# A change to a kernel

A Trainium2 kernel in raw Bass. Each change is traced through the code before it is run; then its result is given, and at the end why.

## The inputs

From the reference program:

~~~python
kernel_name = 'mk_prb_d1_jaxref_r8_b3a478'
_drawn_inputs = setup_inputs
def setup_inputs(seed: int=0):
    np.random.seed(seed)
    _w = jnp.asarray
    def _L0_attn_setup():
        import jax, jax.numpy as jnp
        import numpy as np
        B, N, D_MODEL, H, D_HEAD = (1, 256, 128, 16, 64)
        A0, A1, LIM = (1.0, 1.0, 1.0)
        def _fastmax_causal_p1(q, k, v):
            qn = jnp.max(jnp.linalg.norm(q, axis=-1), axis=-1)[..., None, None]
            kn = jnp.max(jnp.linalg.norm(k, axis=-1), axis=-1)[..., None, None]
            q = LIM * q / qn
            k = LIM * k / kn
            n = q.shape[2]
            kv = jnp.cumsum(k[..., :, None] * v[..., None, :], axis=2)
            num = A0 * jnp.cumsum(v, axis=2) + A1 * jnp.einsum('bhnd,bhnde->bhne', q, kv)
            ksum = jnp.cumsum(k, axis=2)
            den = A0 * jnp.arange(1, n + 1, dtype=q.dtype) + A1 * jnp.einsum('bhnd,bhnd->bhn', q, ksum)
            return num / den[..., None]
        key = jax.random.key(seed)
        ks = jax.random.split(key, 6)
        s = 1.0 / np.sqrt(D_MODEL).astype(np.float32)
        return {'X': jax.random.normal(ks[0], (B, N, D_MODEL), jnp.float32), 'Wq': jax.random.normal(ks[1], (H * D_HEAD, D_MODEL), jnp.float32) * s, 'Wk': jax.random.normal(ks[2], (H * D_HEAD, D_MODEL), jnp.float32) * s, 'Wv': jax.random.normal(ks[3], (H * D_HEAD, D_MODEL), jnp.float32) * s, 'Wo': jax.random.normal(ks[4], (D_MODEL, H * D_HEAD), jnp.float32) * s, 'bo': jnp.zeros((D_MODEL,), jnp.float32)}
    _L0_attn_in = _L0_attn_setup()
    def _L0_ffn_setup():
        import jax, jax.numpy as jnp
        import numpy as np
        NUM_EXPERTS = 8
        TOP_K = 2
        B, T, D, F = (4, 256, 128, 352)
        key = jax.random.key(seed)
        ks = jax.random.split(key, 5)
        return {'x': jax.random.normal(ks[0], (B, T, D), dtype=jnp.float32), 'router_w': jax.random.normal(ks[1], (D, NUM_EXPERTS), dtype=jnp.float32) * 0.02, 'gate_proj': jax.random.normal(ks[2], (NUM_EXPERTS, D, F), dtype=jnp.float32) * 0.02, 'up_proj': jax.random.normal(ks[3], (NUM_EXPERTS, D, F), dtype=jnp.float32) * 0.02, 'down_proj': jax.random.normal(ks[4], (NUM_EXPERTS, F, D), dtype=jnp.float32) * 0.02}
    _L0_ffn_in = _L0_ffn_setup()
    _d = {'L0_attn_X': _L0_attn_in['X'], 'L0_attn_Wq': _L0_attn_in['Wq'], 'L0_attn_Wk': _L0_attn_in['Wk'], 'L0_attn_Wv': _L0_attn_in['Wv'], 'L0_attn_Wo': _L0_attn_in['Wo'], 'L0_attn_bo': _L0_attn_in['bo'], 'L0_ffn_router_w': _L0_ffn_in['router_w'], 'L0_ffn_gate_proj': _L0_ffn_in['gate_proj'], 'L0_ffn_up_proj': _L0_ffn_in['up_proj'], 'L0_ffn_down_proj': _L0_ffn_in['down_proj']}
    _x0 = _d['L0_attn_X']
    _d['L0_attn_X'] = jax.random.normal(jax.random.fold_in(jax.random.key(seed), 1), (8, 1024, 128), dtype=_x0.dtype)
    del _x0
    return _d
def setup_inputs(seed=0):
    import zlib
    import numpy as np
    out = dict(_drawn_inputs(seed))
    spreads = {'L0_attn_bo': (0.0, 0.42)}
    factors = {'L0_ffn_router_w': 8.0,
     'L0_ffn_gate_proj': 8.0,
     'L0_ffn_up_proj': 8.0,
     'L0_ffn_down_proj': 8.0,
     'L0_attn_Wq': 8.0,
     'L0_attn_Wk': 8.0}
    for name, (base, spread) in spreads.items():
        noise = np.random.default_rng([zlib.crc32(name.encode()), seed]).standard_normal(out[name].shape)
        drawn = base * np.exp(spread * noise) if base else spread * noise
        out[name] = jnp.asarray(drawn.astype(out[name].dtype))
    for name, factor in factors.items():
        out[name] = (out[name] * factor).astype(out[name].dtype)
    return out
~~~

## The kernel

This version passes the check below. Parts that the changes do not touch are left out, as marked.

~~~python
import numpy as np
import concourse.bass as bass
from concourse import mybir
from contextlib import ExitStack
B, N, D = 8, 1024, 128
H, DH = 16, 64
E, F = 8, 352
P = 128
C = B * N // P
CB = N // P
HP = H // 2
NCP = CB // 2
SUB = 2 * CB
V1 = DH + 1
K2 = 2
TILES = K2 * C + E
TAIL = 10
CAP = B * N + P
SLOTS = E * CAP + TAIL * P
ROW = D + 4
DST, WGT = D, D + 1
SPARE = E + TAIL
RT = 8
OB = 4
FT = 3
# ... lines 26 to 31 stand in the diff
    i32 = mybir.dt.int32
    ALU, ACT, AX = mybir.AluOpType, mybir.ActivationFunctionType, mybir.AxisListType
    xs_d = nc.dram_tensor("sorted_tokens", (SLOTS, ROW), f32, kind="Internal").ap()
    ys_d = nc.dram_tensor("expert_rows", (K2 * B * N + SPARE * P, D), f32, kind="Internal").ap()
    ctx = ExitStack()
    with ctx:
        at = [nc.sbuf_base]
        def place(name, shape, dt=f32, size=4):
            n = size
            for d in shape[1:]:
                n *= d
            t = nc.alloc_sbuf_tensor_at(name, shape, dt, offset=at[0])
            at[0] += -(-n // 32) * 32
            return t
        at[0] = -(-at[0] // 32) * 32
        xa = place("xa", [P, C, D])
        ident = place("ident", [P, P])
# ... lines 49 to 51 left out
        before, ones = place("before", [P, P], bf16, 2), place("ones", [P, P], bf16, 2)
# ... lines 53 to 61 left out
        iop, dump = place("iop", [P, 1]), place("dump", [P, RT], i32)
# ... lines 63 to 83 left out
        VC = place("VC", [P, 2, HP, V1], bf16, 2)
# ... lines 85 to 89 left out
        xTh, xTl = place("xTh", [P, NCP, 2, P], f32r), place("xTl", [P, NCP, 2, P], f32r)
# ... lines 91 to 112 left out
        assert at[0] <= over_x
        at[0] = over_x
# ... lines 115 to 121 stand in the diff
        aT = place("aT", [P, 2, FT, P])
        yt = place("yt", [P, RT, D])
# ... lines 124 to 129 left out
        blank = place("blank", [P, TAIL, ROW])
# ... lines 131 to 142 left out
        blank2 = place("blank2", [P, E, ROW])
        at[0] = shared
        er = place("er", [P, OB, K2, CB, D])
        ot = place("ot", [P, OB, CB, D])
        end4 = at[0]
        assert max(end_att, end4) <= nc.sbuf_usable_end, (end_att, end4, nc.sbuf_usable_end)
        bank = [ctx.enter_context(nc.psum_tensor(f"bank{n}", [P, 512], f32)) for n in range(NB)]
        sems = {}
# ... lines 151 to 163 stand in the diff
        e_xh, e_xs, e_L, e_f, e_sq, e_mx, e_xsr, e_vcf, e_vc, e_R, e_c, e_rk, e_kn, e_A, e_st, e_rd, e_num, e_v, e_nT, e_y = (
            sem(f"e_{n}") for n in ("xh", "xs", "L", "f", "sq", "mx", "xsr", "vcf", "vc", "R", "c", "rk", "kn", "A", "st",
                                    "rd", "num", "v", "nT", "y"))
        e_n1 = sem("e_n1")
        s_mx, s_croot, s_mm, s_exp, s_rows = sem("s_mx"), sem("s_croot"), sem("s_mm"), sem("s_exp"), sem("s_rows")
        e_q0, e_q, r_slot, r_pad = sem("e_q0"), sem("e_q"), sem("r_slot"), sem("r_pad")
        c_m = [sem("c_m0"), sem("c_m1")]
        c_out = [[sem(f"c_out{k}{s}") for s in range(2)] for k in range(K2)]
        s_blank = sem("s_blank")
# ... lines 173 to 192 stand in the diff
            return slice(DH * n, DH * n + DH)
        def rank_at(b):
            return 3 if b < B - 1 else 1
        def uses_x(G):
            return [("x", G)]
# ... lines 198 to 209 left out
        def uses_D(g):
            return [("D", g, t, hg) for hg in range(2) for t in range(1 if g % CB == CB - 1 else 2)]
# ... lines 212 to 215 left out
        def psum_order():
            for j in range(2):
                yield from uses_x(j)
            for j in range(NCP):
                yield from uses_fills(j, 0)
# ... lines 221 to 227 stand in the diff
                yield from uses_fills(j, 1)
                yield from uses_norm(j, 0)
            yield from uses_V(0)
            yield from uses_norm(3, 1)
            yield from uses_V(1)
# ... lines 233 to 237 left out
            for g in range(C):
                b, c = g // CB, g % CB
                G, more = NCP * (b + 1) + c // 2, b < B - 1
# ... lines 241 to 243 left out
                if c == CB - 1 and more:
# ... lines 245 to 247 left out
                    yield from uses_norm(G, 1)
                    yield ("O", g - 1)
                    yield from uses_T(g)
                    yield ("C", b + 1)
                    yield from uses_D(g + 1)
# ... lines 253 to 270 stand in the diff
                    yield from uses_S(g + 1)
                if c < CB - 2:
                    yield from uses_S(g + 2)
                if c == rank_at(b):
                    yield ("R", b)
                if more:
                    if c > 0:
                        yield from uses_norm(G - 1 + c % 2, 1 - c % 2)
# ... lines 279 to 284 stand in the diff
        AT = {job: n for n, job in enumerate(JOBS)}
        def pbank(*job):
            return bank[AT[job] % NB]
        def st_no(b, c, t, hg):
            return (4 * CB - 2) * b + 4 * c + 2 * t + hg + 1
        FREED = {
# ... lines 291 to 299 left out
            "D": lambda g, t, hg: (e_st, st_no(g // CB, g % CB, t, hg)),
            "N": lambda g, hg, par: (e_num, 4 * g + 2 * hg + par + 1),
# ... lines 302 to 307 stand in the diff
            if n >= 0:
                s, v = FREED[JOBS[n][0]](*JOBS[n][1:])
                pe.wait_ge(s, v)
        block = ctx.enter_context(nc.Block())
        @block.sync
        def _(sp):
            sp.dma_start(xa[:, 0:CB, :], x[0]).then_inc(x_in[0], 16)
            sp.dma_start(wraw[:, 0:H * DH], wkq[:, 0:H * DH]).then_inc(w_in[0], 16)
            sp.dma_start(wraw[:, H * DH:2 * H * DH], wkq[:, H * DH:2 * H * DH]).then_inc(w_in[1], 16)
            sp.dma_start(rwf[:], rw).then_inc(w_in[2], 16)
            sp.dma_start(xa[:, CB:2 * CB, :], x[1]).then_inc(x_in[1], 16)
            sp.dma_start(wvraw[:], wv).then_inc(w_in[3], 16)
            sp.dma_start(WoT[:], wo).then_inc(w_in[4], 16)
            sp.dma_start(bob[:], bo.rearrange("(a d) -> a d", a=1).broadcast_to([P, D])).then_inc(w_in[4], 16)
            for n in range(2, B):
                sp.dma_start(xa[:, n * CB:(n + 1) * CB, :], x[n]).then_inc(x_in[n], 16)
            sp.wait_ge(s_blank, 2)
            sp.dma_start(xs_d[E * CAP:SLOTS, :].rearrange("(t p) d -> p t d", p=P), blank[:]).then_inc(z_tail, 16)
            sp.wait_ge(a_n, 2 * B * NCP)
            sp.dma_start(gu[:], gate_up_w).then_inc(f_w, 16)
            sp.wait_ge(f_dz, 1)
            sp.dma_start(dn[:, 0:2], down_head).then_inc(f_dn, 16)
            sp.dma_start(dn[0:F - 2 * P, 2], down_tail).then_inc(f_dn, 16)
# ... lines 331 to 338 stand in the diff
                row = sp.snap(tile_reg[r % 2], min_val=0, max_val=SLOTS - P)
                sp.dma_start(xt[:, r, :], xs_d[bass.ds(row, P), :]).then_inc(f_xt[r], 16)
            load_tile(0, 0)
# ... lines 342 to 366 stand in the diff
                               base=0, pattern=[[-1, P]], channel_multiplier=1).then_inc(s_const, 1)
            pool.wait_ge(s_wl, 2)
            for t, v in ((blank[:], 0.0), (psel[:], 0.0), (sel[:], 0.0), (tri[:], 1.0), (before[:], 1.0), (ones[:], 1.0),
                         (onesf[:], 1.0), (first[:], 1.0),
                         (xsr[:], 0.0), (pre[:, 0:1], 0.0), (vaug[:, :, :, :, DH:V1], 1.0), (xn[:, :, D:ROW], 0.0)):
# ... lines 372 to 391 left out
            pool.iota(dump[:], pattern=[[P, RT]], base=K2 * B * N, channel_multiplier=1).then_inc(s_late, 1)
# ... lines 393 to 397 left out
            for n in range(6):
                pool.affine_select(out=sel[:], in_=sel[:], compare_op=ALU.not_equal, fill=1.0,
# ... lines 400 to 413 stand in the diff
            def scatter(g, k):
                pool.indirect_dma_start(xs_d, bass.IndirectOffsetOnAxis(ap=slot[:, g % XR, k:k + 1], axis=0),
# ... lines 416 to 422 left out
            for b in range(B):
                pool.wait_ge(r_slot, b + 1)
                if b == 0:
                    pool.wait_ge(z_tail, 16)
                if b == B - 1:
                    pool.wait_ge(a_N, 2 * (b * CB + 1) + 2)
                    pool.memset(blank2[:], 0.0).then_inc(s_blank, 1)
                    pool.wait_ge(s_blank, 3)
                    pool.iota(blank2[:, :, DST], pattern=[[P, E]], base=K2 * B * N, channel_multiplier=1,
                              allow_small_or_imprecise_dtypes=True).then_inc(s_blank, 1)
                    pool.iota(iot[:], pattern=[[1, TILES + 2]], base=0, channel_multiplier=0,
                              allow_small_or_imprecise_dtypes=True).then_inc(s_blank, 1)
                    pool.wait_ge(s_blank, 5)
# ... lines 436 to 442 stand in the diff
                    put_meta(g, 0)
                    scatter(g, 0)
# ... lines 445 to 447 left out
            pool.wait_ge(a_V, 2 * C)
            pool.memset(dn[:, FT - 1], 0.0).then_inc(f_dz, 1)
            for k in range(K2):
# ... lines 451 to 477 stand in the diff
            start_ahead(act, (f_yt, 1), spare=2)
            def batch_root(b):
                act.wait_ge(s_stat, b + 1)
                act.activation(tr[:], tv[:], ACT.Sqrt).then_inc(s_sqrt, 1)
            def normalise(g):
                b = g // CB
                act.wait_ge(s_rs, b + 1)
                if b >= 2:
                    act.wait_ge(c_out[1][g % 2], 16 * ((g - XR) // 2 + 1))
                act.activation(xn[:, g % XR, 0:D], xa[:, g, :], ACT.Identity,
                               scale=rstd[:, g % XR:g % XR + 1], bias=nmr[:, g % XR:g % XR + 1]).then_inc(n_xn, 1)
            def x_hi(G):
                act.wait_ge(a_x, G + 1)
                act.activation(xTh[:, G % NCP].rearrange("p c i -> p (c i)"), pbank("x", G)[:, 0:2 * P], ACT.Copy).then_inc(e_xh, 1)
            def square(G, f):
# ... lines 493 to 496 left out
                src = ks if f < 4 else qs
                act.activation(sq[:, f % 4], src[:, G % NCP, 2 * (f % 4):2 * (f % 4) + 2, :].rearrange("p h i -> p (h i)"),
                               ACT.Square).then_inc(e_sq, 1)
            def keys_out(g):
                act.wait_ge(a_KT, g + 1)
                for par in range(2):
                    act.activation(kn[:, par].rearrange("p h e -> p (h e)"), pbank("KT", g, par)[:], ACT.Copy).then_inc(e_kn, 1)
            def values_out(g):
                for par in range(2):
                    act.wait_ge(a_V, 2 * g + par + 1)
                    act.activation(vaug[:, g % 2, par, :, 0:DH], pbank("V", g, par)[:].rearrange("p (h e) -> p h e", e=DH),
                                   ACT.Copy).then_inc(e_v, 1)
            def heads_out(g):
                for h in range(2):
                    act.wait_ge(a_T, 2 * g + h + 1)
                    act.activation(numT[:, 4 * h:4 * h + 4, :].rearrange("p h i -> p (h i)"), pbank("T", g, h)[:],
                                   ACT.Copy).then_inc(e_nT, 1)
# ... lines 514 to 523 left out
            def weights_hi(n):
                act.wait_ge(w_in[n // 2], 16)
                act.activation(Wh[:, 512 * n:512 * n + 512], wraw[:, 512 * n:512 * n + 512], ACT.Copy).then_inc(s_wh, 1)
# ... lines 527 to 536 left out
            act.activation(rwh[:], rwf[:], ACT.Copy).then_inc(s_wh, 1)
# ... lines 538 to 540 left out
            for n in range(2):
                act.activation(Wvh[:, 512 * n:512 * n + 512], wvraw[:, 512 * n:512 * n + 512], ACT.Copy).then_inc(s_wvh, 1)
            for j in range(NCP):
                for f in range(4):
# ... lines 545 to 554 stand in the diff
            scale_root(0)
            values_out(1)
            keys_out(0)
            scale_q(0, 0)
# ... lines 559 to 564 stand in the diff
                if c > 0:
                    heads_out(g - 1)
                if c == CB - 1 and more:
                    if b < B - 2:
                        normalise(CB * (b + 2))
# ... lines 570 to 576 left out
                    keys_out(g + 2)
# ... lines 578 to 589 stand in the diff
                if g + 2 < C:
# ... lines 591 to 597 left out
                if c in (1, 3, 4) and more:
                    n = c + 1 if c < 4 else c + 2
                    normalise(CB * (b + 1) + n)
                    normalise(CB * (b + 1) + n + 1)
# ... lines 602 to 625 stand in the diff
                    tile_hi(i + 1, 1 - s)
                    act.wait_ge(f_g, ev(1, i))
                    act.wait_ge(f_act, ev(1, i - 2))
                    act.activation(sl[:, s, :], bank[1 + s][:, 0:F], ACT.Silu).then_inc(f_sl, 1)
# ... lines 630 to 644 stand in the diff
                links[0] += 1
                ins.then_inc(s_chain, 1)
                dve.wait_ge(s_chain, links[0])
# ... lines 648 to 653 left out
            def chunk_stats(g):
                if g % CB == 0:
                    dve.wait_ge(x_in[g // CB], 16)
                dve.bn_stats(bns[:, g % CB, :], xa[:, g, :]).then_inc(s_bs, 1)
            def batch_stats(b):
                dve.wait_ge(s_bs, CB * (b + 1))
                for c in range(CB):
                    links[0] += 1
                    dve.bn_aggr(mv[:, c, :], bns[:, c, :]).then_inc(s_chain, 1)
                dve.wait_ge(s_chain, links[0])
                dve.tensor_scalar(tv[:], mv[:, :, 1], EPS, None, ALU.add).then_inc(s_stat, 1)
            def batch_scale(b):
                cs = slice(b % 2 * CB, b % 2 * CB + CB)
                dve.wait_ge(s_sqrt, b + 1)
                rsqrt(rstd[:, cs], tv[:], tr[:], tt[:])
                dve.scalar_tensor_tensor(nmr[:, cs], mv[:, :, 0], -1.0, rstd[:, cs], ALU.mult, ALU.mult).then_inc(s_rs, 1)
            def weights_lo(n):
                o = slice(512 * n, 512 * n + 512)
                dve.wait_ge(s_wh, n + 1)
                dve.tensor_tensor(Wl[:, o], wraw[:, o], Wh[:, o], ALU.subtract).then_inc(s_wl, 1)
            def x_lo(G):
                dve.wait_ge(e_xh, G + 1)
                src = pbank("x", G)
# ... lines 677 to 679 left out
                dve.tensor_reduce(xs[:, 4 * j:4 * j + 4], src[:, 0:2 * P].rearrange("p (s i) -> p s i", i=DH),
                                  AX.X, ALU.add).then_inc(e_xs, 1)
            def copy_fill(G, f):
                dve.wait_ge(a_f, 8 * G + f + 1)
                dst = ks if f < 4 else qs
                dve.tensor_copy(dst[:, G % NCP, 2 * (f % 4):2 * (f % 4) + 2, :].rearrange("p h i -> p (h i)"),
                                pbank("f", G, f)[:]).then_inc(e_f, 1)
            def logits_out(G):
                j = G % NCP
                dve.wait_ge(a_l, G + 1)
                dve.tensor_copy(L[:, G // NCP % 2, 2 * j:2 * j + 2, :].rearrange("p c e -> p (c e)"), pbank("l", G)[:, 0:2 * E]).then_inc(e_L, 1)
# ... lines 691 to 698 left out
            def values_parts(b):
                dve.wait_ge(a_vc, b + 1)
                src = pbank("VC", b)[:].rearrange("p (h e) -> p h e", e=DH)
                part = VC[:, b % 2, :, 0:DH]
                yf, sf = yv[:].rearrange("p h e -> p (h e)"), pbank("VC", b)[:]
                link(dve.tensor_copy(part, src))
                links[0] += 1
                dve.scalar_tensor_tensor(yv[:], part, negf[:, 0:1], src, ALU.mult, ALU.add).then_inc(s_chain, 1)
                dve.wait_ge(s_chain, links[0])
                dve.sem_inc(e_vcf, 1)
                link(dve.tensor_copy(part, yv[:]))
                link(dve.scalar_tensor_tensor(yv[:], part, negf[:, 1:2], yv[:], ALU.mult, ALU.add))
                dve.tensor_copy(part, yv[:]).then_inc(e_vc, 1)
# ... lines 712 to 720 left out
            def scale_out(b):
# ... lines 722 to 724 left out
                dve.tensor_copy(cvec[:], pbank("C", b)[:, 0:HP]).then_inc(e_c, 1)
# ... lines 726 to 728 left out
            def mask(g):
                dve.wait_ge(a_S, g + 1)
                for par in range(2):
                    dve.scalar_tensor_tensor(A[:, g % 2, par], pbank("S", g, par)[:].rearrange("p (h i) -> p h i", i=DH), 1.0,
                                             causal[:].unsqueeze(1).broadcast_to([P, HP, DH]), ALU.add, ALU.mult).then_inc(e_A, 1)
# ... lines 734 to 750 left out
            def state(g):
                b, c = g // CB, g % CB
                for t in range(1 if c == CB - 1 else 2):
                    for hg in range(2):
                        s, hs = 2 * c + t, slice(4 * hg, 4 * hg + 4)
                        dve.wait_ge(a_D, 2 * g + hg + 1)
                        d = pbank("D", g, t, hg)[:, 0:4 * V1]
# ... lines 758 to 765 stand in the diff
                                dve.wait_ge(e_st, st_no(b, c, 0, hg))
                            dve.tensor_tensor(new, d, st[:, s % 4, hs, :].rearrange("p h e -> p (h e)"), ALU.add).then_inc(e_st, 1)
            def attended(g):
                dve.wait_ge(a_O, g + 1)
                dve.tensor_tensor(xa[:, g, :], pbank("O", g)[:, 0:D], xa[:, g, :], ALU.add).then_inc(e_y, 1)
            def add_bias(b):
                if b == 0:
                    dve.wait_ge(w_in[4], 32)
# ... lines 774 to 779 stand in the diff
                link(dve.tensor_tensor(eqw[:], src, best[:].unsqueeze(2).broadcast_to(bc), ALU.is_equal))
# ... lines 781 to 784 left out
            def choose_first(b):
# ... lines 786 to 796 left out
                dve.sem_inc(s_mm, 1)
# ... lines 798 to 805 left out
            def place_rows(b):
                dve.wait_ge(a_r, b + 1)
                cs = slice(b * CB, (b + 1) * CB)
                src = pbank("R", b)
                link(dve.tensor_tensor(t8[:], src[:, 0:E], run[:], ALU.add))
                dve.tensor_tensor(run[:], src[:, E:2 * E], run[:], ALU.add).then_inc(e_rk, 1)
# ... lines 812 to 840 left out
            def rows_of():
# ... lines 842 to 846 left out
                dve.tensor_copy(tile_e[:, 2:TILES + 2], tef[:, 0:TILES]).then_inc(f_te, 1)
# ... lines 848 to 868 left out
            dve.tensor_tensor(rwl[:], rwf[:], rwh[:], ALU.subtract).then_inc(s_wrl, 1)
            weights_lo(2)
            weights_lo(3)
            for j in range(NCP):
                for f in range(4):
                    copy_fill(j, f)
                if j == 0:
                    for n in range(2):
                        o = slice(512 * n, 512 * n + 512)
                        dve.wait_ge(s_wvh, n + 1)
                        dve.tensor_tensor(Wvl[:, o], wvraw[:, o], Wvh[:, o], ALU.subtract).then_inc(s_wvl, 1)
# ... lines 880 to 882 left out
                if j == 1:
                    dve.wait_ge(s_late, 9)
# ... lines 885 to 896 stand in the diff
                    dve.wait_ge(s_const, 15)
# ... lines 898 to 901 left out
                    dve.tensor_scalar(cntf[DH:P, 0:1], cntf[DH:P, 0:1], -float(DH * DH), None, ALU.add).then_inc(s_chain, 1)
                    links[0] += 1
                    dve.tensor_scalar(cntf[:, 1:2], negf[:, 0:1], 1.0, None, ALU.add).then_inc(s_chain, 1)
                    dve.wait_ge(s_chain, links[0])
                    link(dve.tensor_tensor(cntf[:, 0:1], cntf[:, 0:1], cntf[:, 1:2], ALU.mult))
                    for n in range(2):
# ... lines 908 to 920 stand in the diff
                if c == 0 and g > 0:
                    attended(g - 1)
                heads(g)
                if c == CB - 1 and more:
# ... lines 925 to 930 left out
                    scale_out(b + 1)
# ... lines 932 to 939 stand in the diff
                    x_lo(G + 1)
# ... lines 941 to 946 stand in the diff
                    choose_first(b)
# ... lines 948 to 978 left out
                    tiles_of()
# ... lines 980 to 1023 stand in the diff
            start_ahead(pe, (f_aT, 1), spare=1)
            start_ahead(pe, (f_y, 1), spare=2)
# ... lines 1026 to 1029 left out
            def transpose_x(G):
                wait_bank(pe, "x", G)
                pe.wait_ge(n_xn, 2 * G + 2)
                for i in range(2):
                    last = pe.transpose(pbank("x", G)[:, P * i:P * i + P], xn[:, (2 * G + i) % XR, 0:D], ident[:])
                last.then_inc(a_x, 1)
# ... lines 1036 to 1062 left out
            def values(g):
                j, i = g // 2 % NCP, g % 2
                for par in range(2):
# ... lines 1066 to 1069 left out
                    split3(pbank("V", g, par)[:], xTh[:, j, i], xTl[:, j, i], Wvh[:, w], Wvl[:, w]).then_inc(a_V, 1)
# ... lines 1071 to 1079 left out
            def spread(b):
                wait_bank(pe, "C", b)
# ... lines 1082 to 1084 left out
                pe.matmul(pbank("C", b)[:, 0:HP], psel[:], R[:].rearrange("p g l -> p (g l)"), start=True, stop=True).then_inc(a_c, 1)
            def rank(b):
# ... lines 1087 to 1089 left out
                pe.matmul(pbank("R", b)[:, E:2 * E], ones[:], rowsum[:], start=True, stop=True).then_inc(a_r, 1)
# ... lines 1091 to 1116 left out
            def heads_from(g):
# ... lines 1118 to 1120 left out
                for hg in range(2):
                    for par in range(2):
                        wait_bank(pe, "N", g, hg, par)
# ... lines 1124 to 1150 left out
            def outer(g):
                pe.wait_ge(e_kn, 2 * g + 2)
                pe.wait_ge(e_v, 2 * g + 2)
                ts = range(1 if g % CB == CB - 1 else 2)
                for hg in range(2):
                    for t in ts:
                        wait_bank(pe, "D", g, t, hg)
                    for i in range(4):
                        for t in ts:
                            for par in range(2):
                                r = halves(t)
                                last = pe.matmul(pbank("D", g, t, hg)[halves(par), V1 * i:V1 * i + V1], kn[r, par, 4 * hg + i, :],
                                                 vaug[r, g % 2, par, 4 * hg + i, :], start=True, stop=True)
                    last.then_inc(a_D, 1)
# ... lines 1165 to 1184 left out
            for j in range(NCP):
                for f in range(4):
                    fill(j, f)
# ... lines 1188 to 1194 stand in the diff
                for f in range(4, 8):
                    fill(j, f)
# ... lines 1197 to 1205 left out
            for g in range(C):
                b, c = g // CB, g % CB
                G, more = NCP * (b + 1) + c // 2, b < B - 1
# ... lines 1209 to 1211 left out
                if c == CB - 1 and more:
# ... lines 1213 to 1219 left out
                    spread(b + 1)
                    outer(g + 1)
# ... lines 1222 to 1239 stand in the diff
                    scores(g + 1)
                if c < CB - 2:
# ... lines 1242 to 1244 left out
                if more:
                    if c > 0:
                        norms(G - 1 + c % 2, 1 - c % 2)
                    for f in range(4):
# ... lines 1249 to 1254 stand in the diff
            expert_reg = [pe.alloc_register(f"expert{n}") for n in range(4)]
            def load_expert(i, r):
                pe.reg_load(expert_reg[r % 4], tile_e[0:1, bass.ds(i + 2, 1)])
            def tile_expert(r):
                return pe.snap(expert_reg[r % 4], min_val=0, max_val=E - 1)
            def transpose_tile(i, r):
                pe.wait_ge(f_xTl, ev(1, i - 1))
                pe.transpose(bank[0][:, 0:P], xt[:, r, 0:D], ident[:]).then_inc(f_xT, 1)
            def gate_up(i, s, ex, g, free, done):
                pe.wait_ge(free, ev(1, i - 2))
                wh = guh[:, bass.ds(ex, 1), g, :].rearrange("p a f -> p (a f)")
                wl = gul[:, bass.ds(ex, 1), g, :].rearrange("p a f -> p (a f)")
                split3(bank[1 + 2 * g + s][:, 0:F], xtTh[:, s, :], xtTl[:, s, :], wh, wl).then_inc(done, 1)
            def transpose_hidden(i, s):
                pe.wait_ge(f_act, ev(1, i))
                pe.wait_ge(f_aTc, ev(1, i - 1))
                for t in range(FT):
                    last = pe.transpose(bank[5][:, P * t:P * t + P], act_[:, s, P * t:P * t + P], ident[:])
                last.then_inc(f_aT, 1)
            def down_(i, s, ex):
                pe.wait_ge(f_aTc, ev(1, i))
                pe.wait_ge(f_yt, ev(1, i - 2))
                for t in range(FT):
# ... lines 1278 to 1285 stand in the diff
                load_expert(n, n)
            pe.wait_ge(f_wl, E)
            pe.wait_ge(f_dn, 32)
            with pe.Fori(0, TILES // RT) as i4:
                ex2, ex1 = tile_expert(-2), tile_expert(-1)
                for r in range(RT):
                    i, s = i4 * RT + r, r % 2
                    ex = tile_expert(r)
                    pe.wait_ge(f_xTl, ev(1, i))
                    gate_up(i, s, ex, 0, f_sl, f_g)
                    pe.wait_ge(f_xt[(r + 1) % RT], 16 * (i4 + 1) if r < RT - 1 else 16 * (i4 + 2))
                    transpose_tile(i + 1, (r + 1) % RT)
                    transpose_hidden(i - 1, 1 - s)
                    gate_up(i, s, ex, 1, f_act, f_u)
                    load_expert(i + 1, r + 1)
                    down_(i - 2, s, ex2)
                    ex2, ex1 = ex1, ex
# ... lines 1303 to 1309 stand in the diff
    down = a("ffn_down_proj")
    return {
        "x": a("attn_X").reshape(B, CB, P, D).transpose(0, 2, 1, 3),
        "wkq": np.concatenate([a("attn_Wk").T, a("attn_Wq").T], axis=1),
        "wv": a("attn_Wv").reshape(HP, 2, DH, D).transpose(3, 1, 0, 2).reshape(D, H * DH),
# ... lines 1315 to 1335 left out
~~~

## The check

Each version is built for the chip and then run in the instruction-level simulator with its race detector on. The run must end, and the outputs must be finite and agree with the reference within bounds. A version can fail by a data race, a semaphore race, a deadlock, NaN or inf, wrong values, a read of memory that it has not written, or a refusal by the build. The simulator fills memory that was never written with NaN and refuses most reads of bytes that still belong to an earlier tile. The race detector takes semaphore waits and drains, with what follows from them, as order. Queue order serves between TensorE's matmuls and transposes, except in the row-tile case below; on another engine it does not order a compute instruction's write after an earlier compute instruction's read, whatever the distance. It also counts as data races, when nothing orders them, two engines on one PSUM bank and 32-partition quadrant, reads included; two matmuls from different row tiles of one tiling mode into one bank and quadrant; and two Pool instructions in which different Q7 cores both read or both write the same 16 partitions, the cores being counted from each operand's start partition. A wait on an engine's compute instruction covers its earlier compute instructions. Most reads of SBUF or PSUM bytes last written under another tensor's name are refused, padding included.

## Change 1, to the kernel above

~~~diff
--- before.py
+++ after.py
@@ -26,6 +26,7 @@
 AHEAD = 8
 XR = 2 * CB
 NB = 8
+PIECES = [(b, 0, CB) for b in range(B - 1)] + [(B - 1, 0, CB // 2), (B - 1, CB // 2, CB)]
 EPS = 1e-5
 def build(nc, x, wkq, wv, wo, bo, rw, gate_up_w, down_head, down_tail, out):
     f32, f32r, bf16 = mybir.dt.float32, mybir.dt.float32r, mybir.dt.bfloat16
@@ -115,7 +116,6 @@
         dn = place("dn", [P, FT, E, D])
         xt = place("xt", [P, RT, ROW])
         xtTh, xtTl = place("xtTh", [P, 2, P], f32r), place("xtTl", [P, 2, P], f32r)
-        wd = place("wd", [P, RT, 2])
         wdi = place("wdi", [P, RT], i32)
         sl = place("sl", [P, 2, F])
         act_ = place("act_", [P, 2, FT * P])
@@ -151,13 +151,12 @@
         def sem(name):
             sems[name] = ctx.enter_context(nc.semaphore(name))
             return sems[name]
-        phase = sem("phase")
         s_pass = sem("s_pass")
         x_in, w_in = [sem(f"x_in{n}") for n in range(B)], [sem(f"w_in{n}") for n in range(5)]
         s_pool, s_const, s_late = sem("s_pool"), sem("s_const"), sem("s_late")
         s_chain, s_bs, s_stat, s_sqrt, s_rs = sem("s_chain"), sem("s_bs"), sem("s_stat"), sem("s_sqrt"), sem("s_rs")
         s_wh, s_wl, s_wrl, s_wvh, s_wvl = sem("s_wh"), sem("s_wl"), sem("s_wrl"), sem("s_wvh"), sem("s_wvl")
-        z_tail, z_out = sem("z_tail"), sem("z_out")
+        z_tail = sem("z_tail")
         n_xn = sem("n_xn")
         a_x, a_l, a_f, a_n, a_vc, a_c, a_r, a_KT, a_S, a_D, a_I, a_N, a_V, a_T, a_O = (
             sem(f"a_{n}") for n in ("x", "l", "f", "n", "vc", "c", "r", "KT", "S", "D", "I", "N", "V", "T", "O"))
@@ -173,20 +172,17 @@
         f_w, f_wh, f_wl = sem("f_w"), sem("f_wh"), sem("f_wl")
         f_dn, f_dz = sem("f_dn"), sem("f_dz")
         f_xt, f_sc = [sem(f"f_xt{n}") for n in range(RT)], [sem(f"f_sc{n}") for n in range(RT)]
-        f_xT, f_xTh, f_xTl, f_wd, f_wi, f_g, f_u, f_sl, f_act, f_aT, f_aTc, f_y, f_yt = (
+        f_xT, f_xTh, f_xTl, f_wd, f_g, f_u, f_sl, f_act, f_aT, f_aTc, f_y, f_yt = (
             sem(f"f_{n}") for n in
-            ("xT", "xTh", "xTl", "wd", "wi", "g", "u", "sl", "act", "aT", "aTc", "y", "yt"))
-        o_in, o_out = [sem(f"o_in{n}") for n in range(OB)], [sem(f"o_out{n}") for n in range(OB)]
-        o_a, o_b = sem("o_a"), sem("o_b")
+            ("xT", "xTh", "xTl", "wd", "g", "u", "sl", "act", "aT", "aTc", "y", "yt"))
+        o_in, o_out = [sem(f"o_in{n}") for n in range(len(PIECES))], [sem(f"o_out{n}") for n in range(OB)]
+        o_b = sem("o_b")
         f_ms, f_te = sem("f_ms"), sem("f_te")
         def ev(n, c, k=0):
             return n * (c + AHEAD) + k + 1
         def start_ahead(eng, *pairs, spare=0):
             for s, n in pairs:
                 eng.sem_inc(s, n * AHEAD - spare)
-        def barrier(eng, n):
-            eng.drain().then_inc(phase, 1)
-            eng.wait_ge(phase, 5 * n)
         def landed(r):
             return 1 if r < RT - 2 else 2
         def halves(n):
@@ -221,7 +217,7 @@
                 yield from uses_logits(j)
                 if j < 2:
                     yield from uses_x(j + 2)
-                if j == 2:
+                if j == 3:
                     yield ("VC", 0)
                 if j > 0:
                     yield from uses_norm(j - 1, 1)
@@ -253,18 +249,16 @@
                     yield from uses_KT(g + 2)
                     yield from uses_S(g + 1)
                     continue
-                if g + 1 < C:
-                    yield from uses_D(g + 1)
-                if c in (0, 2, 4) and more:
-                    yield from uses_x(G)
                 if g + 2 < C:
                     yield from uses_V(g + 2)
-                if c == 5 and more:
-                    yield from uses_x(G + 1)
+                if c in (0, 2, 4, 5) and more:
+                    yield from uses_x(G + (c == 5))
                 if c == 6 and more:
                     yield ("VC", b + 1)
                 if c > 0:
                     yield ("O", g - 1)
+                if g + 1 < C:
+                    yield from uses_D(g + 1)
                 if g + 2 < C:
                     yield from uses_KT(g + 2)
                 if c == 0:
@@ -279,6 +273,8 @@
                     yield from uses_fills(G, c % 2)
                     if c % 2 == 0:
                         yield from uses_logits(G)
+                if g == C - 1:
+                    yield ("tile",)
                 yield from uses_T(g)
             yield ("O", C - 1)
         JOBS = list(psum_order())
@@ -302,6 +298,7 @@
             "V": lambda g, par: (e_v, 2 * g + par + 1),
             "T": lambda g, h: (e_nT, 2 * g + h + 1),
             "O": lambda g: (e_y, g + 1),
+            "tile": lambda: (f_xTl, ev(1, 0)),
         }
         def wait_bank(pe, *job):
             n = AT[job] - NB
@@ -331,8 +328,10 @@
             for k in range(K2):
                 for s in range(2):
                     sp.wait_ge(c_out[k][s], 16 * (C // 2))
-            sp.wait_ge(z_out, 16 * E)
+            for r in range(RT):
+                sp.wait_ge(f_sc[r], 16 * landed(r))
             sp.wait_ge(f_te, 1)
+            sp.wait_ge(f_ms, 3)
             tile_reg = [sp.alloc_register(f"row{n}") for n in range(2)]
             def load_tile(i, r):
                 sp.reg_load(tile_reg[r % 2], tile_r[0:1, bass.ds(i, 1)])
@@ -342,25 +341,22 @@
             with sp.Fori(0, TILES // RT) as i4:
                 for r in range(RT):
                     i = i4 * RT + r
-                    sp.wait_ge(f_xT, ev(1, i - 3))
-                    sp.wait_ge(f_wd, ev(1, i - 3))
+                    sp.wait_ge(f_yt, ev(1, i - RT + 1))
+                    sp.wait_ge(f_wd, ev(1, i - RT + 1))
                     sp.sem_inc(s_pass, 1)
                     load_tile(i + 1, (r + 1) % RT)
-            barrier(sp, 1)
-            with sp.Fori(0, B // OB) as b4:
-                for s in range(OB):
-                    b = b4 * OB + s
-                    sp.wait_ge(o_b, ev(1, b - OB))
-                    for k in range(K2):
-                        sp.dma_start(er[:, s, k], ys_d[bass.ds((b + B * k) * N, N), :].rearrange("(p c) d -> p c d", p=P)
-                                     ).then_inc(o_in[s], 16)
+            for r in range(RT):
+                sp.wait_ge(f_sc[r], 16 * (TILES // RT + landed(r)))
+            for n, (b, lo, hi) in enumerate(PIECES):
+                if b >= OB:
+                    sp.wait_ge(o_b, b - OB + 1)
+                for k in range(K2):
+                    rows = ys_d[(b + B * k) * N:(b + B * k + 1) * N, :].rearrange("(p c) d -> p c d", p=P)
+                    sp.dma_start(er[:, b % OB, k, lo:hi], rows[:, lo:hi, :]).then_inc(o_in[n], 16)
             for s in range(OB):
-                sp.wait_ge(o_out[s], 16 * (B // OB + 1))
+                sp.wait_ge(o_out[s], 16 * sum(b % OB == s for b, lo, hi in PIECES))
         @block.gpsimd
         def _(pool):
-            start_ahead(pool, (o_a, 1), (f_wi, 1))
-            for t in o_out:
-                pool.sem_inc(t, 16)
             pool.memset(ident[:], 0.0).then_inc(s_pool, 1)
             pool.wait_ge(s_pool, 1)
             pool.affine_select(out=ident[:], in_=ident[:], compare_op=ALU.not_equal, fill=1.0,
@@ -400,14 +396,6 @@
                                    base=-(DH * (n // 3) + SUB * (n % 3)), pattern=[[-1, SUB], [0, DH]],
                                    channel_multiplier=1).then_inc(s_late, 1)
                 pool.wait_ge(s_late, 14 + n)
-            for r in range(RT):
-                for n in range(landed(r)):
-                    if n > 0:
-                        pool.wait_ge(f_sc[r], 16)
-                    pool.indirect_dma_start(ys_d, bass.IndirectOffsetOnAxis(ap=dump[0:16, r:r + 1], axis=0),
-                                            blank[0:16, 0, 0:D], None).then_inc(f_sc[r], 16)
-            for r in range(RT):
-                pool.wait_ge(f_sc[r], 16 * landed(r))
             def put_meta(g, k):
                 pool.tensor_copy(xn[:, g % XR, D:D + 2], meta[:, g, k, :]).then_inc(c_m[k], 1)
                 pool.wait_ge(c_m[k], g + 1)
@@ -436,7 +424,11 @@
                     pool.wait_ge(r_pad, 1)
                     for e in range(E):
                         pool.indirect_dma_start(xs_d, bass.IndirectOffsetOnAxis(ap=pad[:, e:e + 1], axis=0),
-                                                blank2[:, e, :], None).then_inc(z_out, 16)
+                                                blank2[:, e, :], None).then_inc(f_sc[e], 16)
+                    for r in range(RT - 2, RT):
+                        pool.wait_ge(f_sc[r], 16)
+                        pool.indirect_dma_start(ys_d, bass.IndirectOffsetOnAxis(ap=dump[0:16, r:r + 1], axis=0),
+                                                blank2[0:16, r, 0:D], None).then_inc(f_sc[r], 16)
                 for c in range(CB):
                     g = b * CB + c
                     pool.wait_ge(a_N, 2 * (b * CB + (4 + c if b < B - 1 else 2 + c // 2)) + 1)
@@ -451,27 +443,19 @@
                 for s in range(2):
                     pool.wait_ge(c_out[k][s], 16 * (C // 2))
             pool.memset(act_[:], 0.0).then_inc(f_ms, 1)
-            pool.memset(wd[:], 0.0).then_inc(f_ms, 1)
+            pool.memset(xt[:, RT - 2:RT, D:ROW], 0.0).then_inc(f_ms, 1)
             pool.memset(aT[:], 0.0).then_inc(f_ms, 1)
             with pool.Fori(0, TILES // RT) as i4:
                 for r in range(RT):
                     i = i4 * RT + r
                     pool.wait_ge(f_sc[r], 16 * (i4 + landed(r)))
                     pool.wait_ge(f_wd, ev(1, i))
-                    pool.sem_inc(s_pass, 1)
-                    pool.tensor_copy(wdi[:, r:r + 1], wd[:, r, 0:1]).then_inc(f_wi, 1)
-                    pool.wait_ge(f_wi, ev(1, i))
                     pool.wait_ge(f_yt, ev(1, i))
                     pool.sem_inc(s_pass, 1)
                     pool.indirect_dma_start(ys_d, bass.IndirectOffsetOnAxis(ap=wdi[:, r:r + 1], axis=0),
                                             yt[:, r, :], None).then_inc(f_sc[r], 16)
             for r in range(RT):
                 pool.wait_ge(f_sc[r], 16 * (TILES // RT + landed(r)))
-            barrier(pool, 1)
-            with pool.Fori(0, B // OB) as b4:
-                for s in range(OB):
-                    pool.wait_ge(o_in[s], 16 * K2 * (b4 + 1))
-                    pool.tensor_tensor(er[:, s, 0], er[:, s, 0], er[:, s, 1], ALU.add).then_inc(o_a, 1)
         @block.scalar
         def _(act):
             start_ahead(act, (f_xTh, 1), (f_sl, 1))
@@ -545,10 +529,6 @@
                     square(j, f)
                 if j < 2:
                     x_hi(j + 2)
-                if j == 2:
-                    batch_root(1)
-                    normalise(CB)
-                    normalise(CB + 1)
                 for f in range(4, 8):
                     square(j, f)
             values_out(0)
@@ -559,6 +539,9 @@
             scale_q(0, 1)
             keys_out(1)
             scale_q(0, 2)
+            batch_root(1)
+            normalise(CB)
+            normalise(CB + 1)
             for g in range(C):
                 b, c = g // CB, g % CB
                 G, more = NCP * (b + 1) + c // 2, b < B - 1
@@ -578,12 +561,10 @@
                     scale_q(b + 1, 1)
                     scale_q(b + 1, 2)
                     continue
-                if c in (0, 2, 4) and more:
-                    x_hi(G)
                 if g + 2 < C:
                     values_out(g + 2)
-                if c == 5 and more:
-                    x_hi(G + 1)
+                if c in (0, 2, 4, 5) and more:
+                    x_hi(G + (c == 5))
                 if c == rank_at(b):
                     act.wait_ge(s_mm, b + 1)
                     act.activation(mm[:], mm[:], ACT.Exp).then_inc(s_exp, 1)
@@ -602,24 +583,24 @@
                 if more:
                     for f in range(4):
                         square(G, 4 * (c % 2) + f)
-                if b == B - 1 and c >= 6:
-                    if c == 6:
+                if b == B - 1 and c in (5, 6):
+                    if c == 5:
                         act.wait_ge(f_w, 16)
                         act.wait_ge(a_N, 2 * (g - 1) + 2)
                         act.wait_ge(f_te, 1)
-                    for e in range(4 * (c - 6), 4 * (c - 6) + 4):
+                    for e in range(4 * (c - 5), 4 * (c - 5) + 4):
                         act.activation(guh[:, e], gu[:, e], ACT.Copy).then_inc(f_wh, 1)
+            def tile_hi(i, s, src=bank[0]):
+                act.wait_ge(f_xT, ev(1, i))
+                act.wait_ge(f_u, ev(1, i - 2))
+                act.activation(xtTh[:, s, :], src[:, 0:P], ACT.Copy).then_inc(f_xTh, 1)
+            tile_hi(0, 0, pbank("tile"))
             heads_out(C - 1)
             act.preload_act_table(ACT.Silu)
-            def tile_hi(i, s):
-                act.wait_ge(f_xT, ev(1, i))
-                act.wait_ge(f_u, ev(1, i - 2))
-                act.activation(xtTh[:, s, :], bank[0][:, 0:P], ACT.Copy).then_inc(f_xTh, 1)
             def result(i, r, s, uses):
                 act.wait_ge(f_y, ev(1, i))
                 act.wait_ge(f_sc[r], 16 * uses)
-                act.activation(yt[:, r, :], bank[6 + s][:, 0:D], ACT.Copy, scale=wd[:, r, 1:2]).then_inc(f_yt, 1)
-            tile_hi(0, 0)
+                act.activation(yt[:, r, :], bank[6 + s][:, 0:D], ACT.Copy, scale=xt[:, r, WGT:WGT + 1]).then_inc(f_yt, 1)
             with act.Fori(0, TILES // RT) as i4:
                 for r in range(RT):
                     i, s = i4 * RT + r, r % 2
@@ -630,15 +611,12 @@
                     result(i - 2, (r - 2) % RT, s, i4 + 1)
             result(TILES - 2, RT - 2, 0, TILES // RT + 1)
             result(TILES - 1, RT - 1, 1, TILES // RT + 1)
-            barrier(act, 1)
-            with act.Fori(0, B // OB) as b4:
-                for s in range(OB):
-                    b = b4 * OB + s
-                    act.wait_ge(o_b, ev(1, b))
-                    act.dma_start(out[bass.ds(b, 1)].rearrange("a p c d -> p (a c) d"), ot[:, s]).then_inc(o_out[s], 16)
+            for n, (b, lo, hi) in enumerate(PIECES):
+                act.wait_ge(o_b, n + 1)
+                act.dma_start(out[b, :, lo:hi], ot[:, b % OB, lo:hi]).then_inc(o_out[b % OB], 16)
         @block.vector
         def _(dve):
-            start_ahead(dve, (f_xTl, 1), (f_wd, 1), (f_act, 1), (o_b, 1))
+            start_ahead(dve, (f_xTl, 1), (f_wd, 1), (f_act, 1))
             start_ahead(dve, (f_aTc, 1), spare=1)
             links = [0]
             def link(ins):
@@ -758,8 +736,6 @@
                         new = st[:, (s + 1) % 4, hs, :].rearrange("p h e -> p (h e)")
                         if s == 0:
                             dve.wait_ge(z_tail, 16)
-                            for r in range(RT):
-                                dve.wait_ge(f_sc[r], 16 * landed(r))
                             dve.tensor_copy(new, d).then_inc(e_st, 1)
                         else:
                             if t == 1:
@@ -774,6 +750,12 @@
                 dve.wait_ge(n_xn, CB * (b + 1))
                 xb = xa[:, b * CB:(b + 1) * CB, :]
                 link(dve.tensor_tensor(xb, xb, bob[:].unsqueeze(1).broadcast_to([P, CB, D]), ALU.add))
+            def tile_lo(i, s, src=bank[0]):
+                dve.wait_ge(f_xTh, ev(1, i))
+                dve.tensor_tensor(xtTl[:, s, :], src[:, 0:P], xtTh[:, s, :], ALU.subtract).then_inc(f_xTl, 1)
+            def tile_meta(i, r, uses):
+                dve.wait_ge(f_sc[r], 16 * (uses + landed(r)))
+                dve.tensor_copy(wdi[:, r:r + 1], xt[:, r, DST:DST + 1]).then_inc(f_wd, 1)
             bc = [P, CB, E]
             full = [P, TILES + 2, E]
             def first_of(best, src, k):
@@ -885,12 +867,10 @@
                     values_before(0)
                 if j > 0:
                     norm_max(j - 1, 1)
-                if j == 1:
-                    for c in range(CB, 2 * CB):
-                        chunk_stats(c)
-                    batch_stats(1)
                 for f in range(4, 8):
                     copy_fill(j, f)
+                if j == 3:
+                    values_parts(0)
                 norm_max(j, 0)
                 if j == 2:
                     dve.wait_ge(s_late, 9)
@@ -908,13 +888,15 @@
                         links[0] += 1
                         dve.tensor_copy(VC[:, n, :, DH], cntf[:, 0:1].broadcast_to([P, HP])).then_inc(s_chain, 1)
                     dve.wait_ge(s_chain, links[0])
-                    values_parts(0)
-                    batch_scale(1)
             norm_max(3, 1)
             scale_of(0)
             scale_out(0)
             mask(0)
             state(0)
+            for c in range(CB, 2 * CB):
+                chunk_stats(c)
+            batch_stats(1)
+            batch_scale(1)
             for g in range(C):
                 b, c = g // CB, g % CB
                 G, more = NCP * (b + 1) + c // 2, b < B - 1
@@ -932,8 +914,6 @@
                     state(g + 1)
                     mask(g + 1)
                     continue
-                if g + 1 < C:
-                    state(g + 1)
                 if c in (0, 2, 4) and more:
                     x_lo(G)
                 if c == 5 and more:
@@ -941,6 +921,8 @@
                     values_before(b + 1)
                 if c > 0:
                     attended(g - 1)
+                if g + 1 < C:
+                    state(g + 1)
                 if c == 6 and more:
                     values_parts(b + 1)
                 if c == 0 and not more:
@@ -980,44 +962,40 @@
                 if b == B - 1 and c == 4:
                     rows_of()
                 if b == B - 1 and c == 6:
-                    dve.wait_ge(z_out, 16 * E)
+                    for r in range(RT):
+                        dve.wait_ge(f_sc[r], 16 * landed(r))
+                if g == C - 1:
+                    tile_lo(0, 0, pbank("tile"))
+                    tile_meta(0, 0, 0)
                 if b == B - 1 and c >= 6:
-                    for e in range(4 * (c - 6), 4 * (c - 6) + 4):
+                    for e in range(6 * (c - 6), 6 if c == 6 else E):
                         dve.wait_ge(f_wh, e + 1)
                         dve.tensor_tensor(gul[:, e], gu[:, e], guh[:, e], ALU.subtract).then_inc(f_wl, 1)
             attended(C - 1)
-            def tile_lo(i, s):
-                dve.wait_ge(f_xTh, ev(1, i))
-                dve.tensor_tensor(xtTl[:, s, :], bank[0][:, 0:P], xtTh[:, s, :], ALU.subtract).then_inc(f_xTl, 1)
-            def tile_meta(i, r):
-                dve.wait_ge(f_wi, ev(1, i - RT))
-                dve.wait_ge(f_yt, ev(1, i - RT))
-                dve.tensor_copy(wd[:, r, :], xt[:, r, D:D + 2]).then_inc(f_wd, 1)
             def hidden_out(i, s):
                 dve.wait_ge(f_aT, ev(1, i))
                 dve.wait_ge(f_y, ev(1, i - 2))
                 dve.tensor_copy(aT[:, s].rearrange("p t i -> p (t i)"), bank[5][:, 0:FT * P]).then_inc(f_aTc, 1)
             dve.wait_ge(f_ms, 3)
-            tile_lo(0, 0)
-            tile_meta(0, 0)
             with dve.Fori(0, TILES // RT) as i4:
                 for r in range(RT):
                     i, s = i4 * RT + r, r % 2
                     tile_lo(i + 1, 1 - s)
-                    tile_meta(i + 1, (r + 1) % RT)
+                    tile_meta(i + 1, (r + 1) % RT, i4 if r < RT - 1 else i4 + 1)
                     hidden_out(i - 1, 1 - s)
                     dve.wait_ge(f_sl, ev(1, i))
                     dve.wait_ge(f_u, ev(1, i))
                     dve.wait_ge(f_aT, ev(1, i - 2))
                     dve.tensor_tensor(act_[:, s, 0:F], bank[3 + s][:, 0:F], sl[:, s, :], ALU.mult).then_inc(f_act, 1)
             hidden_out(TILES - 1, 1)
-            barrier(dve, 1)
-            with dve.Fori(0, B // OB) as b4:
-                for s in range(OB):
-                    b = b4 * OB + s
-                    dve.wait_ge(o_out[s], 16 * (b4 + 1))
-                    dve.wait_ge(o_a, ev(1, b))
-                    dve.tensor_tensor(ot[:, s], er[:, s, 0], xa[:, bass.ds(b * CB, CB), :], ALU.add).then_inc(o_b, 1)
+            for n, (b, lo, hi) in enumerate(PIECES):
+                s = b % OB
+                dve.wait_ge(o_in[n], 16 * K2)
+                if b >= OB and lo == 0:
+                    dve.wait_ge(o_out[s], 16)
+                o_ = ot[:, s, lo:hi]
+                link(dve.tensor_tensor(o_, er[:, s, 0, lo:hi], xa[:, b * CB + lo:b * CB + hi, :], ALU.add))
+                dve.tensor_tensor(o_, o_, er[:, s, 1, lo:hi], ALU.add).then_inc(o_b, 1)
         @block.tensor
         def _(pe):
             start_ahead(pe, (f_xT, 1), (f_g, 1), (f_u, 1))
@@ -1188,7 +1166,7 @@
                 logits(j)
                 if j < 2:
                     transpose_x(j + 2)
-                if j == 2:
+                if j == 3:
                     sums(0)
                 if j > 0:
                     norms(j - 1, 1)
@@ -1222,18 +1200,16 @@
                     keys(g + 2)
                     scores(g + 1)
                     continue
-                if g + 1 < C:
-                    outer(g + 1)
-                if c in (0, 2, 4) and more:
-                    transpose_x(G)
                 if g + 2 < C:
                     values(g + 2)
-                if c == 5 and more:
-                    transpose_x(G + 1)
+                if c in (0, 2, 4, 5) and more:
+                    transpose_x(G + (c == 5))
                 if c == 6 and more:
                     sums(b + 1)
                 if c > 0:
                     project(g - 1)
+                if g + 1 < C:
+                    outer(g + 1)
                 if g + 2 < C:
                     keys(g + 2)
                 if c == 0:
@@ -1249,6 +1225,10 @@
                         fill(G, 4 * (c % 2) + f)
                     if c % 2 == 0:
                         logits(G)
+                if g == C - 1:
+                    wait_bank(pe, "tile")
+                    pe.wait_ge(f_xt[0], 16)
+                    pe.transpose(pbank("tile")[:, 0:P], xt[:, 0, 0:D], ident[:]).then_inc(f_xT, 1)
                 turn(g)
             project(C - 1)
             pe.wait_ge(e_y, C)
@@ -1278,8 +1258,6 @@
                     last = pe.matmul(bank[6 + s][:, 0:D], aT[:, s, t, :], dn[:, t, bass.ds(ex, 1), :].rearrange("p a f -> p (a f)"),
                                      start=(t == 0), stop=(t == FT - 1))
                 last.then_inc(f_y, 1)
-            pe.wait_ge(f_xt[0], 16)
-            transpose_tile(0, 0)
             pe.wait_ge(f_ms, 3)
             pe.wait_ge(f_te, 1)
             for n in (-2, -1, 0):
@@ -1303,7 +1281,6 @@
             transpose_hidden(TILES - 1, 1)
             for n in (TILES - 2, TILES - 1):
                 down_(n, n % 2, tile_expert(n))
-            barrier(pe, 1)
 def laid_out(inputs):
     def a(name):
         return np.asarray(inputs["L0_" + name])
~~~

### Trace

1. Hunks in order.
- `PIECES` is added: (0..6, 0, 8), (7,0,4), (7,4,8).
- `wd` is dropped, so buffers placed after it move down 64 bytes.
- Semaphores `phase`, `z_out`, `f_wi`, `o_a` and `barrier` go; `o_in` becomes nine.
- PSUM order: VC(0) moves to j==3, D(g+1) goes after O(g-1), x goes after V, and a `("tile",)` job comes before T(C-1).
- SP: new waits on `f_sc` and `f_ms`, loop waits on `f_yt`/`f_wd`, an unrolled output phase.
- Pool: start-up dumps go, pads count on `f_sc[e]`, two dumps read `blank2`, the `xt` tail is memset, and the `wdi` copy and the output add go.
- Act: batch 1's root and normalise move later, `guh` starts one chunk earlier, tile 0 is converted before `heads_out(C-1)`, scale comes from `xt`.
- DVE: batch 1 statistics, `values_parts(0)` and `state(g+1)` move; `tile_lo`/`tile_meta` move up; `gul` is split 6+2; the output has two adds.
- PE: the same reorder, with tile 0's transpose inside the attention loop.

2. VC(0). The PE order at j==3 is fills(3,0), logits, VC, norm(2,1), fills(3,1), norm(3,0). DVE frees VC only after `copy_fill(3,4..7)`. Could a fill reuse VC's bank eight jobs later? In the old order DVE consumed norm(1,1), four fills and norm(2,0) before `values_parts(0)`, and that run ended. Hence 2n+4 is at most 7 and n is 1. Now n+4 = 5 jobs precede the release, below 8. `negf` is used in the j==2 block, before j==3.

3. Batch 1 statistics. DVE reaches `batch_scale(1)` after `state(0)` and waits `s_sqrt` 2. Act gives it in `batch_root(1)`, after `keys_out(1)`. Does Act's route there need DVE work queued behind `batch_scale(1)`? The printed suppliers, `scale_of(0)`, `scale_out(0)` and `batch_stats(1)` among them, all stand earlier in DVE. The PE prologue's tail is left out, so KT(1)'s bank cannot be numbered; the printed order of the other engines shows no cycle. `normalise(8)` waits `s_rs` 2 and is still ahead of `normalise(10)`, so the `n_xn` counts hold.

4. D after O. PE: values, transpose_x, sums, project(g-1), outer(g+1). DVE: x_lo, values_before, attended(g-1), state(g+1), values_parts. Psum order matches PE. At c==6, VC is followed by O, two D, two KT and then later jobs; DVE needs only O and D before releasing VC, so no cycle appears. At c==0, the fourth D reaches back no further than N(g) or a job of this iteration; `heads(g)` releases N before `state(g+1)`. State slots: `state(g+1)` writes slots (2c+3)%4 and (2c+4)%4, the latter read by chunk g's heads, whose `a_N` DVE met in `heads(g)`.

5. `f_sc`. Pads give every slot 16. For r = 6, 7 Pool waits `f_sc[r]` 16 and dumps, reaching 32. That equals `landed(r)` = 1 or 2. Act's `result(-2, 6, 0, 1)` waits 16. At i4 = 1 tile 6 needs 32, and the dump gives it. Last: `result(134, 6, 0, 18)` needs 288 = 16·(2+16). Pool's wait in each trip serialises increments per slot, so no two in-flight DMAs share a threshold. `state` loses its `f_sc` waits because only the tail DMA (`z_tail`) still reads `blank`, and that wait stays.

6. Dump source and targets. `blank2[0:16, r, 0:D]` is zeroed before `s_blank` 3; the iota touches only `DST`. DVE waits all `f_sc` before its c==6 `gul` write, covering the ten DMAs reading `blank2`. Later scatters to the same spare rows follow `f_wd`, which follows that DVE wait. Whether `dump` lies clear of `shared` is in left-out lines.

7. Tile 0 early. SP loads `xt[:,0]` after `c_out`, `f_sc`, `f_te` and `f_ms` 3. Pool reaches `f_ms` after `a_V` 2C, issued at c==5, and its scatters need `a_N` only to chunk 5 of the batch. So PE's wait at g==C-1 needs nothing queued behind it. `f_xT` goes 8→9 = ev(1,0); Act waits 9, and `f_u` 7 against an initial 8. DVE's `tile_lo` waits `f_xTh` 9, given after Act's loop, which needs nothing of DVE after that point. T(C-1) reaches back eight jobs to N banks already released by `heads`. The first `gate_up` waits `f_xTl` ev(1,0), so the tile bank is read out first.

8. Bytes under `xtTh`, `xtTl`, `wdi`. They lie where `xt`, `wd` and `act_` stood; Pool already cleared `wd` and `act_` after `a_V` 2C in the passing layout, and the new writers follow that via `f_xt[0]`. The overlaid names are not printed.

9. Main loop. `tile_meta(i+1)` rewrites a `wdi` slot after `f_sc` 16·(uses+landed): at r==7, i4==0, slot 0 needs 32, the pad plus tile 0's scatter. SP loads tile i+1 after `f_yt` ev(1,i-7): at i=4 the value is 6, the initial count; at i=5 it is 7, given by `result(-2)`, which reads `xt[:,6,WGT]`. Who writes those first bytes? Pool's memset `xt[:, RT - 2:RT, D:ROW]`, reached by Act through PE's `f_ms` 3 and `f_y`. The DVE float-to-i32 copy replaces Pool's; row numbers are exact below 2^24.

10. `guh` at c==5. Act waits `a_N` 2(C-4)+2, one chunk weaker than before, plus `f_te` from `rows_of` at c==4. Is some reader alive under `guh[0:4]`? The placement lines are left out, so this stays open; DVE routing scratch is closed by `f_te`. DVE's `f_wh` 6 at c==6 is met by Act's own c==6, so there is no deadlock.

11. Output without barriers. SP waits 16·(17+landed) on every slot. The last of these scatters followed `f_yt`, hence `f_y`, hence every earlier PE instruction, the last `f_aTc` and `f_act`; Act's `tile_hi(136)` and DVE's `tile_meta(136)` are earlier in their queues, and PE waited for the last `xt` load. So `er` may overwrite. `o_in[n]` reaches 32. For b=4, SP waits `o_b` 1; for both b=7 pieces, 4. DVE waits `o_out[s]` 16 before reusing `ot`; slot 3 ends at 48 = 16·3. The second add reads `ot` after `link`'s wait. `attended(C-1)` reaches the final `xa` read through PE's `e_y` C wait. Shapes [P,4,D] agree on both sides.

12. Weighing. No printed count disagrees, and the removed names have no printed user left. The riskiest new access is Act's scale read of `xt[:, r, WGT]` held against SP's reload; `sp.wait_ge(f_yt, ev(1, i - RT + 1))` closes it. What remains is overlays in unprinted placement lines, chiefly the earlier `guh`, which would show as a data race. The forecast is a pass.

Verdict before the run: it passes the check (chance of passing: 77 in 100).

### Result

The version passed the check. It also gave the right result on a Trainium2 chip.

## Why change 1 passed

A near version failed with a semaphore race:

~~~text
SemaphoreRace: DVE (I-7975) waits for semaphore $217 o_in3 >= 64, which can be met by SP (I-377) (incremented it to 48), SP (I-378) (incremented it to 64) and also by SP (I-380) (incremented it to 80), SP (I-381) (incremented it to 96): on hardware the wait may pass after either.
~~~

From that version to this one:

~~~diff
--- before.py
+++ after.py
@@ -176,5 +176,5 @@
             sem(f"f_{n}") for n in
             ("xT", "xTh", "xTl", "wd", "g", "u", "sl", "act", "aT", "aTc", "y", "yt"))
-        o_in, o_out = [sem(f"o_in{n}") for n in range(OB)], [sem(f"o_out{n}") for n in range(OB)]
+        o_in, o_out = [sem(f"o_in{n}") for n in range(len(PIECES))], [sem(f"o_out{n}") for n in range(OB)]
         o_b = sem("o_b")
         f_ms, f_te = sem("f_ms"), sem("f_te")
@@ -353,5 +353,5 @@
                 for k in range(K2):
                     rows = ys_d[(b + B * k) * N:(b + B * k + 1) * N, :].rearrange("(p c) d -> p c d", p=P)
-                    sp.dma_start(er[:, b % OB, k, lo:hi], rows[:, lo:hi, :]).then_inc(o_in[b % OB], 16)
+                    sp.dma_start(er[:, b % OB, k, lo:hi], rows[:, lo:hi, :]).then_inc(o_in[n], 16)
             for s in range(OB):
                 sp.wait_ge(o_out[s], 16 * sum(b % OB == s for b, lo, hi in PIECES))
@@ -989,9 +989,7 @@
                     dve.tensor_tensor(act_[:, s, 0:F], bank[3 + s][:, 0:F], sl[:, s, :], ALU.mult).then_inc(f_act, 1)
             hidden_out(TILES - 1, 1)
-            seen = [0] * OB
-            for b, lo, hi in PIECES:
+            for n, (b, lo, hi) in enumerate(PIECES):
                 s = b % OB
-                seen[s] += 1
-                dve.wait_ge(o_in[s], 16 * K2 * seen[s])
+                dve.wait_ge(o_in[n], 16 * K2)
                 if b >= OB and lo == 0:
                     dve.wait_ge(o_out[s], 16)
~~~

The riskiest place is batch 7, which `PIECES` splits into (7, 0, 4) and (7, 4, 8), both in slot 3. Before each, SP waits only `sp.wait_ge(o_b, b - OB + 1)`, that is 4, so all four loads can be in flight together.

In the near version they shared `o_in[b % OB]`. Batch 3 had brought `o_in3` to 32. The first half raised it to 48 and 64 (I-377, I-378), the second to 80 and 96 (I-380, I-381). DVE's wait for 64 could be met partly by the second half while the first had not landed. The first add could then read rows still holding batch 3.

This version increments `o_in[n]` and waits `dve.wait_ge(o_in[n], 16 * K2)`. Each semaphore receives exactly two loads and is awaited at their full 32, so nothing else can meet it.

The rule is in the message and in the Trainium skill's page on DMA, which says that two DMAs in flight on one semaphore can satisfy a wait meant for the earlier one. Slots 0 to 2 were safe even when shared: the later batch's loads wait on an `o_b` value that follows DVE's wait for the earlier batch. The near version was not run on a chip.

The trace in hindsight. The forecast was right. Step 11 decided the output phase: it counted `o_in[n]` to 32 and `o_b` 4 for both halves. It never asked why the two halves of batch 7 need separate semaphores, the very point the near version fails on.

Step 8 is false: `xtTh` and `xtTl` do not "lie where `xt`, `wd` and `act_` stood". They are placed before the removed `wd` and do not move. Only later buffers shift by 64 bytes, and `wdi` takes the first 32 bytes of `wd`'s place.

Step 7 is also false where it says that T(C-1) reaches back eight jobs to N banks. Between T(C-2) and T(C-1) the order has the four N jobs, O(C-2) and the tile job, so each of the two T(C-1) jobs reaches back to a T(C-2) job. Act frees that bank with `heads_out(g - 1)` in its last loop trip, so no deadlock follows.

The numbers 288, 32 and 48 hold. Step 2 rested on an inferred norm job count, and steps 3, 4, 6, 8 and 10 on left-out lines. The pass settles step 10's doubt about `guh` for the checker.

To carry over. When a change splits one transfer into pieces that can be in flight together, check that no wait for one piece can be met by another piece's increments on a shared semaphore.
